# A change to a kernel

A Trainium2 kernel in raw Bass. Each change is traced through the code before it is run; then its result is given, and at the end why.

## The inputs

From the reference program:

~~~python
kernel_name = 'mk_perceiver_d1_seqx_r4_7c4dc3'
~~~

The reference program's inputs, by name, type and shape:

~~~text
x: float32 [1, 128, 256]
ctx_1024: float32 [1, 12544, 256]
L0_xattn_Wq: float32 [256, 256]
L0_xattn_bq: float32 [256]
L0_xattn_Wk: float32 [256, 256]
L0_xattn_bk: float32 [256]
L0_xattn_Wv: float32 [256, 256]
L0_xattn_bv: float32 [256]
L0_attn_w_ln1: float32 [256]
L0_attn_w_ln2: float32 [256]
L0_attn_W_qkvz: float32 [256, 3072]
L0_attn_W_ba: float32 [256, 16]
L0_attn_conv_w: float32 [2048, 4]
L0_attn_dt_bias: float32 [8]
L0_attn_A_log: float32 [8]
L0_attn_gate_norm_w: float32 [128]
L0_attn_W_out: float32 [1024, 256]
L0_attn_W_router: float32 [256, 8]
L0_attn_W_gate_e: float32 [8, 256, 128]
L0_attn_W_up_e: float32 [8, 256, 128]
L0_attn_W_down_e: float32 [8, 128, 256]
L0_ffn_rw1: float32 [256, 1024]
L0_ffn_rb1: float32 [1024]
L0_ffn_rw2: float32 [1024, 8]
L0_ffn_rb2: float32 [8]
L0_ffn_W1: float32 [8, 256, 1024]
L0_ffn_b1: float32 [8, 1024]
L0_ffn_W2: float32 [8, 1024, 256]
L0_ffn_b2: float32 [8, 256]
~~~

## The kernel

This version passes the check below. Parts that the changes do not touch are left out, as marked.

~~~python
from contextlib import ExitStack
import concourse.bass as bass
from concourse import mybir
P = 128
T = 128
D = 256
DC = D // P
S = 12544
GT = 7
NG = S // P // GT
RING = 4
GK = GT * P
HALF = GK // 2
HK, HV = 4, 8
KEY, VAL = HK * P, HV * P
CONV = 2 * KEY + VAL
NCH = CONV // P
E = 8
FF = 1024
FC = FF // P
SLOTS = 4
LEVELS = 7
CHANNELS = (1, 0, 2, 3)
POOL_CHUNKS = 5
BLOCK_LEVEL = 5
V_LEVELS = (4, 5)
LN_EPS, RMS_EPS = 1e-5, 1e-6
NORM = 1.0 / 16.0
F32 = mybir.dt.float32
F32R = mybir.dt.float32r
U32 = mybir.dt.uint32
ALU = mybir.AluOpType
ACT = mybir.ActivationFunctionType
AX = mybir.AxisListType.X
def columns(sizes):
    at, out = 0, {}
    for name, n in sizes:
        out[name] = (at, at + n)
        at += n
    return out, at
EARLY, EARLY_N = columns([
# ... lines 42 to 47 left out
EARLY_CUTS = (0, EARLY["wq"][0], EARLY["wv"][0], EARLY_N)
LATE, LATE_USED = columns([
    ("qkvz", DC * (CONV + VAL)), ("ba", DC * 2 * HV), ("out", HV * D), ("gate", DC * E * P),
    ("up", DC * E * P), ("down", E * D), ("router", DC * E), ("rw1", DC * FF), ("rw2", FC * E)])
EXPERT_N = DC * FF + FC * D
LATE_PARTS = 10
FIRST_PARTS = 5
W_SLOTS = 2
PART_N = -(-LATE_USED // LATE_PARTS)
LATE_N = PART_N * LATE_PARTS
# ... lines 58 to 60 left out
def perceiver(nc, early, late, experts, ctx, ctx_T, bv, b2, out):
    with ExitStack() as stack:
        def sb(name, cols, dt=F32, rows=P):
            return stack.enter_context(nc.sbuf_tensor(name, [rows, cols], dt))
        def sem(name):
            return stack.enter_context(nc.semaphore(name))
        E_sb = sb("early_sb", EARLY_N)
        W_sb = sb("late_sb", LATE_N + W_SLOTS * EXPERT_N)
        with ExitStack() as overlay:
            w2_hi, h_hi = [overlay.enter_context(nc.sbuf_tensor(name, [P, cols], F32R)) for name, cols in
                           (("w2_hi", 2 * FC * D), ("h_hi", 2 * FF))]
        R1 = sb("ring", RING * GT * D)
        def parts(overlay, name, cols):
            return [overlay.enter_context(nc.sbuf_tensor(f"{name}_{part}", [P, cols], F32R)) for part in ("hi", "lo")]
# ... lines 75 to 77 left out
        with ExitStack() as overlay:
            PT = parts(overlay, "probsT", GK)
        with ExitStack() as overlay:
            w2_lo, h_lo = [overlay.enter_context(nc.sbuf_tensor(name, [P, cols], F32R)) for name, cols in
# ... lines 82 to 85 left out
        gateT = R2[0:E, 7168:7168 + P]
        b2_sb = sb("b2_sb", D, rows=E)
        psum = stack.enter_context(nc.psum_tensor("psum", [P, 8, 512], F32))
        bank = [psum[:, i, :] for i in range(8)]
        def early_at(name):
            a, b = EARLY[name]
            return E_sb[:, a:b]
        def late_at(name, **kw):
            a, b = LATE[name]
            return W_sb[:, a:b].rearrange("p (c n) -> p c n", **kw)
        x = early_at("x")
        ident = early_at("ident")
# ... lines 98 to 115 left out
        slots = [W_sb[:, LATE_N + j * EXPERT_N:LATE_N + (j + 1) * EXPERT_N] for j in range(W_SLOTS)]
# ... lines 117 to 119 left out
        G = R2[:, 4096:4096 + D]
# ... lines 121 to 123 left out
        AW = R1[:, 0:2048].rearrange("p (h a t) -> p h a t", h=HV, a=2)
        DT = R1[:, 2048:3072].rearrange("p (h t) -> p h t", h=HV)
        gstrict = R1[:, 3072:4096].rearrange("p (h t) -> p h t", h=HV)
        X = R1[:, 4096:5120].rearrange("p (h t) -> p h t", h=HV)
        Y = R1[:, 5120:6144].rearrange("p (h t) -> p h t", h=HV)
# ... lines 129 to 134 left out
        core = R2[:, 7168:8192].rearrange("p (h t) -> p h t", h=HV)
# ... lines 136 to 142 left out
        h32 = R1[:, 6144:7168].rearrange("p (c t) -> p c t", c=FC)
        hT = [part[:, :].rearrange("p (z c t) -> p z c t", z=2, c=FC) for part in (h_hi, h_lo)]
        w2 = [part[:, :].rearrange("p (z c n) -> p z c n", z=2, c=FC) for part in (w2_hi, w2_lo)]
        warm = sb("warm", P)
        xn = sb("xn", D)
        xT = sb("xT", D)
        QT = R2[:, 6784:7040]
        OT = R2[:, 7040:7296]
        scratch = R2[:, 7680:7936]
        hh = sb("hh", D)
        O = sb("O", D)
# ... lines 154 to 156 left out
        smalls, SMALL_N = columns([
            ("stats", 6), ("mv", 2), ("sd", 2), ("rs", 2), ("qb", 1), ("M", RING), ("mx", 1), ("nb", 2), ("dm", 2),
            ("al", 2), ("rowsum", 2), ("l", 1), ("rl", 1), ("w1p", DC), ("w2p", DC), ("negA", HV), ("beta", HV),
            ("u", HV), ("au", HV), ("sp", HV), ("g", HV), ("ba", 2 * HV), ("n2", 2 * HK), ("kap", HV), ("ki", HK), ("kn", HK), ("eq", HK),
            ("ms", HV), ("f", HV), ("lg", E), ("top", 8), ("w", 2), ("th", 1), ("idf", 8), ("e1", E), ("e2", E),
            ("route", E), ("gate", E), ("eps", 4), ("marks", 8), ("spare", 2)])
        sm = sb("smalls", SMALL_N)
        topi = sb("topi", 8, U32)
        def s_(name, a=0, b=None):
            lo, hi = smalls[name]
            return sm[:, lo + a:(hi if b is None else lo + b)]
        names = """early_in tables_in rows_in late_in out_done
            consts_set warm_set eps_set
            late2_in wqk_in dve_chain act_chain pool_chain conv_v steps_zeroed y_free mx_done l_done out_ready y_ident
            ln_var ln_sd ln_xn ln_T ln_xT q_ready q_done g_ready g_done bv_ready
            ctx_hi ctx_lo probsT_hi scores_ready max_ready exp_done alpha_done probs_transposed probsT_lo pv_done acc_done
            o_T o_copied att_ready
            var1_done sd1_done xz_done xz_T xz_copied_dve xz_copied_act x2_copied_act ba_done ba_read u_ready ln1p_done rates_done gs_done
            proj_bank tap0_done conv_done silu_done z_done zs_done
            beta_done sq_done n2_done n2_read kn_in decay_done exp_decay dt_done gram_done aw_done vT_done bv_done
            y_init x_T x_init t_mm t_done ty_mm y_done delta_mm delta_done o_mm osq_done ms_done f_sd f_done core_dve core_act zo_done raw_v core_T coreT_done
            out_mm h_done hsd_done x2_done x2_T x2_copied_dve lg_mm th_in th_done gu_mm gact_done prod_done prod_T prodT_done
            moe_mm x3_done ln3_sd xf_done xf_T xf_copied r1_mm rel_dve rel_act sc_mm sc_in sc_th gate_done gate_T gateT_done b2_mm
            h_mm w2_hi_done w2_lo_pool w2_lo_dve h_act h_dve h_hi_done h_lo_done y_mm h0_done""".split()
        s = {n: sem(n) for n in names}
        ctx_in = [sem(f"ctx_in{r}") for r in range(RING)]
        ctxT_in = [sem(f"ctxT_in{r}") for r in range(RING)]
        x_done = [sem(f"x_done{r}") for r in range(2)]
        slot_in = [sem(f"slot_in{r}") for r in range(SLOTS)]
        def half(t, c):
            return t[:, c * P:(c + 1) * P]
        def block_pairs(bs):
            return [(slice(r, r + bs), slice(r + bs, r + 2 * bs)) for r in range(0, P, 2 * bs)]
        def slot_full(i, j):
            return i * 16 + 16
        def slot_w2(j):
            return slots[j][:, DC * FF:EXPERT_N].rearrange("p (c n) -> p c n", c=FC)
        block = stack.enter_context(nc.Block())
        @block.sync
        def _(sp):
            def early_part(i, done):
                at = slice(EARLY_CUTS[i], EARLY_CUTS[i + 1])
                sp.dma_start(E_sb[:, at], early[:, at]).then_inc(s[done], 16)
            early_part(0, "early_in")
            early_part(1, "wqk_in")
            sp.dma_start(bv_sb[:, :], bv).then_inc(s["rows_in"], 16)
            sp.dma_start(b2_sb[:, :], b2).then_inc(s["rows_in"], 16)
            ctx_g = ctx.rearrange("(p g t) d -> p g (t d)", p=P, g=NG)
            R1g = R1[:, :].rearrange("p (r n) -> p r n", r=RING)
            def group(g, r):
                sp.dma_start(R1g[:, r, :], ctx_g[:, g, :]).then_inc(ctx_in[r], 16)
            def part(i, done):
                sp.dma_start(W_sb[:, bass.ts(i, PART_N)], late[i, :, :]).then_inc(s[done], 16)
            def group_T(g, r):
                sp.dma_start(ringT[:, r].rearrange("p c k -> p (c k)"), ctx_T[g, :, :]).then_inc(ctxT_in[r], 16)
            def next_T(g, r):
                sp.wait_ge(s["scores_ready"], g + 1)
                group_T(g + RING, r)
            def next_N(g, r):
                sp.wait_ge(s["ctx_lo"], g + 1)
                group(g + RING, r)
            group_T(0, 0)
            group(0, 0)
            early_part(2, "tables_in")
            for r in range(1, RING):
                group_T(r, r)
                group(r, r)
            next_T(0, 0)
            for i in range(NG - RING):
                if i + 1 < NG - RING:
                    next_T(i + 1, (i + 1) % RING)
                next_N(i, i % RING)
                if i % 2 == 0:
                    part(i // 2, "late_in")
            for i in range(FIRST_PARTS, LATE_PARTS):
                part(i, "late2_in")
            sp.wait_ge(s["scores_ready"], NG)
            for j in range(SLOTS):
                if j == W_SLOTS:
                    sp.wait_ge(s["pv_done"], NG)
                sp.dma_start(slots[j], experts[j, :, :]).then_inc(slot_in[j], 16)
            for j in range(SLOTS):
                sp.wait_ge(s["y_mm"], j + 3)
                sp.dma_start(slots[j], experts[SLOTS + j, :, :]).then_inc(slot_in[j], 16)
            sp.wait_ge(s["out_ready"], 1)
            sp.dma_start(out, O[:, :]).then_inc(s["out_done"], 16)
            sp.wait_ge(s["out_done"], 16)
        @block.gpsimd
        def _(pool):
            nc.gpsimd.memset(warm[:, :], 1.0).then_inc(s["warm_set"], 1)
            nc.gpsimd.memset(s_("eps", 0, 1), LN_EPS).then_inc(s["eps_set"], 1)
            nc.gpsimd.memset(s_("eps", 1, 2), LN_EPS * RMS_EPS).then_inc(s["eps_set"], 1)
            nc.gpsimd.memset(s_("eps", 2, 3), RMS_EPS).then_inc(s["eps_set"], 1)
            nc.gpsimd.memset(s_("eps", 3, 4), 1.0).then_inc(s["eps_set"], 1)
            nc.gpsimd.memset(sixteenth[:, :], NORM).then_inc(s["consts_set"], 1)
            nc.gpsimd.memset(O[:, :], 0.0).then_inc(s["consts_set"], 1)
            nc.gpsimd.memset(s_("l"), 0.0).then_inc(s["consts_set"], 1)
            nc.gpsimd.memset(s_("M", 0, 1), -3e38).then_inc(s["consts_set"], 1)
            def ctx_lo_parts(g, r):
                pool.wait_ge(s["ctx_hi"], g + 1)
                nc.gpsimd.tensor_tensor(ctxNv[1][:, r % 2], ring[:, r], ctxNv[0][:, r % 2], ALU.subtract).then_inc(s["ctx_lo"], 1)
            with pool.Fori(0, 3) as i:
                for j in range(RING):
                    ctx_lo_parts(i * RING + j, j)
            for g in range(3 * RING, NG):
                ctx_lo_parts(g, g % RING)
            pool.wait_ge(s["pv_done"], NG)
            pool.wait_ge(s["early_in"], 16)
            nc.gpsimd.tensor_copy(Y, ident.rearrange("p (a t) -> p a t", a=1).to_broadcast([P, HV, P])).then_inc(s["y_ident"], 1)
            for i in range(2):
                nc.gpsimd.memset(steps[i], 0.0).then_inc(s["steps_zeroed"], 1)
            pool.wait_ge(s["tables_in"], 16)
            pool.wait_ge(s["rates_done"], 1)
            nc.gpsimd.tensor_tensor(gstrict, strict.rearrange("p (a t) -> p a t", a=1).to_broadcast([P, HV, T]),
                                    s_("g").rearrange("p (h t) -> p h t", t=1).to_broadcast([P, HV, T]), ALU.mult).then_inc(s["gs_done"], 1)
            for b in range(2):
                pool.wait_ge(s["exp_decay"], b + 1)
                d = DT[:, 4 * b:4 * b + 4, :]
                nc.gpsimd.tensor_tensor(d, d, tri.rearrange("p (a t) -> p a t", a=1).to_broadcast([P, 4, T]), ALU.mult).then_inc(s["dt_done"], 1)
            for b in range(2):
                pool.wait_ge(s["raw_v"], b + 1)
                chunks = slice(2 * HK + 4 * b, 2 * HK + 4 * b + 4)
                for d in range(4):
                    w = conv_w[:, chunks, 3 - d:4 - d].to_broadcast([P, 4, T - d])
                    product = qkvT[:, chunks, :] if d == 0 else tap[:, 4 * b:4 * b + 4, d:T]
                    nc.gpsimd.tensor_tensor(product, rawv[:, 4 * b:4 * b + 4, 0:T - d], w, ALU.mult).then_inc(s["pool_chain"], 1)
                    pool.wait_ge(s["pool_chain"], 6 * b + max(1, 2 * d))
                    if d > 0:
                        nc.gpsimd.tensor_tensor(qkvT[:, chunks, d:T], qkvT[:, chunks, d:T], product, ALU.add)\
                            .then_inc(s["conv_v" if d == 3 else "pool_chain"], 1)
                        pool.wait_ge(s["conv_v"] if d == 3 else s["pool_chain"], b + 1 if d == 3 else 6 * b + 2 * d + 1)
            for lv in range(3, LEVELS):
                pool.wait_ge(s["ty_mm"], 2 * (lv - 2))
                nc.gpsimd.memset(steps[lv % 2], 0.0).then_inc(s["steps_zeroed"], 1)
            with pool.Fori(0, E // SLOTS) as i:
                for j in range(SLOTS):
                    e = i * SLOTS + j
                    pool.wait_ge(s["w2_hi_done"], e + 1)
                    at = slice(0, POOL_CHUNKS)
                    nc.gpsimd.tensor_tensor(w2[1][:, j % 2, at], slot_w2(j)[:, at], w2[0][:, j % 2, at], ALU.subtract).then_inc(s["w2_lo_pool"], 1)
        @block.tensor
        def _(pe):
            def keep_warm(n):
                for _ in range(n):
                    nc.tensor.matmul(bank[7][:, 0:P], warm[:, :], warm[:, :], start=True, stop=True)
            def transposes(pairs, done):
                for o, i in pairs:
                    last = nc.tensor.transpose(o, i, ident)
                last.then_inc(done, 1)
            def wide(o, lhs, rhs, n=DC):
                for c in range(n):
                    last = nc.tensor.matmul(o, lhs(c), rhs(c), start=(c == 0), stop=(c == n - 1))
                return last
# ... lines 310 to 316 left out
            pe.wait_ge(s["consts_set"], 4)
            nc.tensor.matmul(bank[3][:, 0:D], sixteenth[:, :], bv_sb[:, :], start=True, stop=True).then_inc(s["bv_ready"], 1)
            pe.wait_ge(s["ln_xT"], 1)
            for m in range(DC):
# ... lines 321 to 325 left out
            a = EARLY["bk"][0]
            wide(bank[6][:, D:D + 1], lambda c: half(QT, c), lambda c: E_sb[:, a + c:a + c + 1]).then_inc(s["g_ready"], 1)
            def scores(g, r, filled, first=False):
                if not first:
                    pe.wait_ge(s["exp_done"], g - 1)
                pe.wait_ge(ctxT_in[r], filled)
                for hf in range(2):
                    last = wide(bank[2 * (r % 2) + hf][:, 0:HALF], lambda c: G[:, c * P:(c + 1) * P],
                                lambda c: ringT[:, r, c, hf * HALF:(hf + 1) * HALF])
                last.then_inc(s["scores_ready"], 1)
            def probs_transposes(g, first=False):
                pe.wait_ge(s["exp_done"], g + 1)
                if not first:
                    pe.wait_ge(s["probsT_lo"], g * 2)
                for q, tiles in ((0, range(0, 4)), (1, range(4, 7))):
                    transposes([(bank[4 + q][:, (t % 4) * P:(t % 4 + 1) * P], probs[:, t * P:(t + 1) * P]) for t in tiles],
                               s["probs_transposed"])
            def attend(g, r):
                pe.wait_ge(s["acc_done"], g + 1)
                pe.wait_ge(s["ctx_lo"], g + 1)
                terms = [(t, a, b) for tiles in (range(4), range(4, GT)) for a, b in ((0, 0), (1, 0), (0, 1)) for t in tiles]
                for i, (t, a, b) in enumerate(terms):
                    if i == 0:
                        pe.wait_ge(s["probsT_lo"], g * 2 + 1)
                    if i == 4 * 3:
                        pe.wait_ge(s["probsT_lo"], g * 2 + 2)
                    last = nc.tensor.matmul(bank[6 + r % 2][:, 0:D], probsT[a][:, t, :], ctxNv[b][:, r % 2, t, :],
                                            start=(i == 0), stop=(i == len(terms) - 1))
                last.then_inc(s["pv_done"], 1)
# ... lines 355 to 380 left out
            def project(i):
                for k in range(4):
                    n = 4 * CHANNELS[i] + k
                    last = wide(bank[1 + i][:, k * P:(k + 1) * P], lambda c: w_qkvz[:, c, n * P:(n + 1) * P], lambda c: half(xT, c))
                last.then_inc(s["proj_bank"], 1)
            def project_z(b):
                wide(bank[5 + b][:, :], lambda c: half(xT, c),
                     lambda c: w_qkvz[:, c, CONV + 512 * b:CONV + 512 * (b + 1)]).then_inc(s["z_done"], 1)
# ... lines 389 to 401 left out
            def lengths(first):
                for c in range(first, first + HK):
                    last = nc.tensor.matmul(bank[0][:, c:c + 1], squares[:, c, :], ones[:, 0:1], start=True, stop=True)
                last.then_inc(s["n2_done"], 1)
            def gram(k, other):
                o = bank[1 + k // 2][:, (k % 2) * 256 + other * P:(k % 2) * 256 + (other + 1) * P]
                return nc.tensor.matmul(o, qkvT[:, HK + k, :], qkvT[:, HK + k if other == 0 else k, :], start=True, stop=True)
# ... lines 409 to 482 left out
            def core_transposes(b):
                pe.wait_ge(s["core_dve"], b + 1)
                pe.wait_ge(s["core_act"], b + 1)
                transposes([(bank[3 + b][:, k * P:(k + 1) * P], core[:, 4 * b + k, :]) for k in range(4)], s["core_T"])
            def project_out(heads):
                pe.wait_ge(s["coreT_done"], heads[0] // 4 + 1)
                for h in heads:
                    last = nc.tensor.matmul(bank[0][:, 0:D], coreT[:, h, :], w_out[:, h, :], start=(h == 0), stop=(h == HV - 1))
                return last
# ... lines 492 to 502 left out
            pe.wait_ge(s["late2_in"], 16 * (LATE_PARTS - FIRST_PARTS))
            wide(bank[1][:, D:D + E], lambda c: half(xT, c), lambda c: w_router[:, c, :]).then_inc(s["lg_mm"], 1)
            def gate_up(b, o, w):
                wide(bank[o + b][:, :], lambda c: half(xT, c), lambda c: w[:, c, 512 * b:512 * (b + 1)]).then_inc(s["gu_mm"], 1)
            def products(b):
                pe.wait_ge(s["prod_done"], 4 * b + 4)
                transposes([(bank[3 + b][:, k * P:(k + 1) * P], prod[:, 4 * b + k, :]) for k in range(4)], s["prod_T"])
            def downs(experts):
                pe.wait_ge(s["prodT_done"], experts[0] // 4 + 1)
                for e in experts:
                    last = nc.tensor.matmul(bank[0][:, 0:D], prodT[:, e, :], w_down[:, e, :], start=(e == 0), stop=(e == E - 1))
                return last
# ... lines 515 to 531 left out
                if n % 2:
                    last.then_inc(s["r1_mm"], 1)
            for n in range(FC):
                if n % 4 == 0:
                    pe.wait_ge(s["rel_dve"], n // 4 + 1)
                if n % 4 == 2:
                    pe.wait_ge(s["rel_act"], n // 4 + 1)
                last = nc.tensor.matmul(bank[0][:, D:D + E], relT[:, n, :], rw2[:, n, :], start=(n == 0), stop=(n == FC - 1))
            last.then_inc(s["sc_mm"], 1)
            def hidden(i, j):
                w1 = slots[j][:, 0:DC * FF].rearrange("p (c n) -> p c n", c=DC)
                pe.wait_ge(slot_in[j], slot_full(i, j))
                for b in range(2):
                    for k in range(4):
                        n = 4 * b + k
                        last = wide(bank[3 + 2 * (j % 2) + b][:, k * P:(k + 1) * P], lambda c: w1[:, c, n * P:(n + 1) * P], lambda c: half(xT, c))
                    last.then_inc(s["h_mm"], 1)
            def output(i, j):
                e = i * SLOTS + j
                pe.wait_ge(s["y_free"], e + 1)
                pe.wait_ge(s["w2_lo_pool"], e + 1)
                pe.wait_ge(s["w2_lo_dve"], e + 1)
                terms = [(n, a, b) for chunks in (range(4), range(4, FC)) for a, b in ((0, 0), (1, 0), (0, 1)) for n in chunks]
                for t, (n, a, b) in enumerate(terms):
                    if t % 12 == 0:
                        pe.wait_ge(s["h_lo_done"], e * 2 + (t // 12 + 3))
                    last = nc.tensor.matmul(bank[1 + j % 2][:, 0:D], hT[a][:, j % 2, n, :], w2[b][:, j % 2, n, :],
                                            start=(t == 0), stop=(t == len(terms) - 1))
                last.then_inc(s["y_mm"], 1)
            with pe.Fori(0, E // SLOTS) as i:
                hidden(i, 0)
                for j in range(SLOTS):
                    if j < SLOTS - 1:
                        hidden(i, j + 1)
                    output(i, j)
            pe.wait_ge(s["gate_done"], 1)
            nc.tensor.transpose(bank[7][0:E, 0:P], s_("gate"), ident).then_inc(s["gate_T"], 1)
            pe.wait_ge(s["gateT_done"], 1)
            nc.tensor.matmul(bank[0][:, 0:D], gateT[:, :], b2_sb[:, :], start=True, stop=True).then_inc(s["b2_mm"], 1)
        @block.scalar
        def _(act):
            chain = [0]
            def link(ins):
                chain[0] += 1
                ins.then_inc(s["act_chain"], 1)
                act.wait_ge(s["act_chain"], chain[0])
            act.wait_ge(s["eps_set"], 4)
            nc.scalar.activation(s_("spare", 0, 1), s_("eps", 3, 4), ACT.Sqrt).then_inc(s["act_chain"], 1)
            chain[0] += 1
            act.wait_ge(s["early_in"], 16)
            act.wait_ge(s["ln_var"], 1)
            nc.scalar.activation(s_("sd", 0, 1), s_("mv", 1, 2), ACT.Sqrt, bias=s_("eps", 0, 1)).then_inc(s["ln_sd"], 1)
            nc.scalar.activation(s_("negA"), early_at("A_log"), ACT.Exp)
            act.wait_ge(s["q_ready"], 1)
            a = EARLY["bq"][0]
            for m in range(DC):
                nc.scalar.activation(QT[:, m * P:(m + 1) * P], bank[5][:, m * P:(m + 1) * P], ACT.Identity,
                                     bias=E_sb[:, a + m:a + m + 1]).then_inc(s["q_done"], 1)
            def exps(g, r, first=False):
                act.wait_ge(s["max_ready"], g + 1)
                if not first:
                    act.wait_ge(s["probs_transposed"], g * 2)
                act.wait_ge(s["acc_done"], g + 1)
                b = r % 2
                nc.scalar.activation(probs[:, :].rearrange("p (z k) -> p z k", z=2), psum[:, 2 * b:2 * b + 2, 0:HALF], ACT.Exp,
                                     bias=s_("nb", b, b + 1), accum_out=s_("rowsum", b, b + 1)).then_inc(s["exp_done"], 1)
                nc.scalar.activation(s_("al", b, b + 1), s_("M", (r + 1) % RING, (r + 1) % RING + 1), ACT.Exp, scale=-1.0,
                                     bias=s_("M", r, r + 1)).then_inc(s["alpha_done"], 1)
            def ctx_hi_parts(g, r, filled, first=False):
                act.wait_ge(ctx_in[r], filled)
                if not first:
                    act.wait_ge(s["pv_done"], g - 1)
                nc.scalar.activation(ctxNv[0][:, r % 2], ring[:, r], ACT.Copy).then_inc(s["ctx_hi"], 1)
            def probs_hi_parts(g, first=False):
                if not first:
                    act.wait_ge(s["pv_done"], g)
                for q, tiles in ((0, 4), (1, 3)):
                    act.wait_ge(s["probs_transposed"], g * 2 + (q + 1))
                    nc.scalar.activation(probsT[0][:, 4 * q:4 * q + tiles, :], bank[4 + q][:, 0:tiles * P].rearrange("p (t q) -> p t q", q=T),
                                         ACT.Copy).then_inc(s["probsT_hi"], 1)
            ctx_hi_parts(0, 0, 16, first=True)
            ctx_hi_parts(1, 1, 16, first=True)
# ... lines 614 to 622 left out
            act.wait_ge(s["o_T"], 1)
            nc.scalar.activation(OT[:, :], bank[0][:, 0:D], ACT.Copy).then_inc(s["o_copied"], 1)
            act.wait_ge(s["var1_done"], 1)
            nc.scalar.activation(s_("sd", 1, 2), s_("mv", 1, 2), ACT.Sqrt, bias=s_("eps", 1, 2), scale=1.0 + RMS_EPS).then_inc(s["sd1_done"], 1)
            nc.scalar.activation(s_("sd", 0, 1), s_("mv", 1, 2), ACT.Sqrt, bias=s_("eps", 0, 1)).then_inc(s["sd1_done"], 1)
            act.wait_ge(s["xz_T"], 1)
            nc.scalar.activation(half(xT, 1), bank[6][:, 0:P], ACT.Copy, scale=s_("w1p", 1, 2)).then_inc(s["xz_copied_act"], 1)
            link(nc.scalar.activation(s_("spare", 1, 2), s_("eps", 3, 4), ACT.Exp))
            act.wait_ge(s["tables_in"], 16)
# ... lines 632 to 658 left out
            def silu_v(b):
                act.wait_ge(s["conv_v"], b + 1)
                at = slice(2 * HK + 4 * b, 2 * HK + 4 * b + 4)
                nc.scalar.activation(qkvT[:, at, :], qkvT[:, at, :], ACT.Silu).then_inc(s["silu_done"], 1)
            def copy_x(lv):
                act.wait_ge(s["x_T"], 2 * lv + 1)
                nc.scalar.activation(X[:, 0:4, :], bank[3][:, :].rearrange("p (h t) -> p h t", h=4), ACT.Copy).then_inc(x_done[0], 1)
# ... lines 666 to 682 left out
            for b in range(2):
                act.wait_ge(s["delta_mm"], b + 1)
                nc.scalar.activation(delta[:, 4 * b:4 * b + 4, :], bank[3 + b][:, :].rearrange("p (h t) -> p h t", h=4), ACT.Copy).then_inc(s["delta_done"], 1)
            act.wait_ge(s["o_mm"], 1)
            nc.scalar.activation(squares[:, 0:4, :], bank[5][:, :].rearrange("p (h t) -> p h t", h=4), ACT.Square).then_inc(s["osq_done"], 1)
# ... lines 688 to 704 left out
            act.wait_ge(s["x2_T"], 1)
            nc.scalar.activation(half(xT, 1), bank[2][:, 0:P], ACT.Copy, scale=s_("w2p", 1, 2)).then_inc(s["x2_copied_act"], 1)
            link(nc.scalar.activation(scratch[:, :], hh[:, :], ACT.Square, accum_out=s_("sd", 0, 1)))
            nc.scalar.activation(s_("sd", 1, 2), s_("sd", 0, 1), ACT.Sqrt, scale=1.0 / D, bias=s_("eps", 2, 3)).then_inc(s["hsd_done"], 1)
            act.wait_ge(s["th_in"], 1)
            nc.scalar.activation(s_("th"), s_("dm", 0, 1), ACT.Tanh, scale=0.5).then_inc(s["th_done"], 1)
# ... lines 711 to 715 left out
            for b in range(2):
                act.wait_ge(s["prod_T"], b + 1)
                nc.scalar.activation(prodT[:, 4 * b:4 * b + 4, :], bank[3 + b][:, :].rearrange("p (h t) -> p h t", h=4), ACT.Copy).then_inc(s["prodT_done"], 1)
            act.wait_ge(s["x3_done"], 1)
            nc.scalar.activation(s_("sd", 0, 1), s_("mv", 1, 2), ACT.Sqrt, bias=s_("eps", 0, 1)).then_inc(s["ln3_sd"], 1)
            a = EARLY["rb1"][0]
            for i in (1, 3):
                act.wait_ge(s["r1_mm"], i + 1)
                for n in (2 * i, 2 * i + 1):
                    last = nc.scalar.activation(relT[:, n, :], half(bank[3 + i], n % 2), ACT.Relu, bias=E_sb[:, a + n:a + n + 1])
                last.then_inc(s["rel_act"], 1)
            act.wait_ge(s["sc_in"], 1)
            nc.scalar.activation(s_("th"), s_("dm", 0, 1), ACT.Tanh, scale=0.5).then_inc(s["sc_th"], 1)
            a = EARLY["b1"][0]
            act.wait_ge(s["moe_mm"], 1)
            with act.Fori(0, E // SLOTS) as i:
                for j in range(SLOTS):
                    e = i * SLOTS + j
                    act.wait_ge(slot_in[j], slot_full(i, j))
                    act.wait_ge(s["y_mm"], e + 1)
                    nc.scalar.activation(w2[0][:, j % 2], slot_w2(j), ACT.Copy).then_inc(s["w2_hi_done"], 1)
                    act.wait_ge(s["h_mm"], e * 2 + 1)
                    act.wait_ge(s["h_lo_done"], e * 2 + 1)
                    for k in range(4):
                        last = nc.scalar.activation(h32[:, k, :], bank[3 + 2 * (j % 2)][:, k * P:(k + 1) * P], ACT.Relu,
                                                    bias=E_sb[:, bass.ds(i * (SLOTS * FC) + (a + j * FC + k), 1)])
                    last.then_inc(s["h_act"], 1)
                    act.wait_ge(s["h_act"], e + 1)
                    nc.scalar.activation(hT[0][:, j % 2, 0:4, :], h32[:, 0:4, :], ACT.Copy).then_inc(s["h_hi_done"], 1)
                    act.wait_ge(s["h_dve"], e + 1)
                    nc.scalar.activation(hT[0][:, j % 2, 4:8, :], h32[:, 4:8, :], ACT.Copy).then_inc(s["h_hi_done"], 1)
            act.wait_ge(s["gate_T"], 1)
            nc.scalar.activation(gateT[:, :], bank[7][0:E, 0:P], ACT.Copy).then_inc(s["gateT_done"], 1)
        @block.vector
        def _(dve):
            V = nc.vector
            chain = [0]
            def link(ins):
                chain[0] += 1
                ins.then_inc(s["dve_chain"], 1)
                dve.wait_ge(s["dve_chain"], chain[0])
            def moments(t):
                link(V.bn_stats(s_("stats"), t))
                return V.bn_aggr(s_("mv"), s_("stats"))
            V.memset(s_("marks", 0, 1), 0.0).then_inc(s["y_free"], 2)
            V.memset(s_("marks", 1, 2), 0.0).then_inc(s["y_mm"], 2)
            V.memset(s_("marks", 5, 6), 0.0).then_inc(s["h_lo_done"], 2)
            V.memset(s_("marks", 2, 3), 0.0).then_inc(s["acc_done"], 2)
            dve.wait_ge(s["early_in"], 16)
            moments(x).then_inc(s["ln_var"], 1)
            dve.wait_ge(s["ln_sd"], 1)
            link(V.reciprocal(s_("rs", 0, 1), s_("sd", 0, 1)))
            V.tensor_scalar(xn[:, :], x, s_("mv", 0, 1), s_("rs", 0, 1), ALU.subtract, ALU.mult).then_inc(s["ln_xn"], 1)
            V.tensor_scalar(s_("w1p"), early_at("w_ln1"), 1.0, None, ALU.add).then_inc(s["dve_chain"], 1)
            V.tensor_scalar(s_("w2p"), early_at("w_ln2"), 1.0, None, ALU.add).then_inc(s["dve_chain"], 1)
            chain[0] += 2
            dve.wait_ge(s["ln_T"], 1)
            V.tensor_copy(xT[:, :], bank[4][:, 0:D]).then_inc(s["ln_xT"], 1)
            dve.wait_ge(s["bv_ready"], 1)
            V.tensor_tensor(xb[:, :], bank[3][:, 0:D], x, ALU.add).then_inc(s["g_done"], 1)
            dve.wait_ge(s["g_ready"], 1)
            V.tensor_copy(s_("qb"), bank[6][:, D:D + 1]).then_inc(s["g_done"], 1)
# ... lines 778 to 780 left out
            def maxima(g, r):
                b = r % 2
                dve.wait_ge(s["scores_ready"], g + 1)
                V.tensor_reduce(s_("mx"), psum[:, 2 * b:2 * b + 2, 0:HALF], mybir.AxisListType.XY, ALU.max).then_inc(s["mx_done"], 1)
                dve.wait_ge(s["mx_done"], g * 2 + 1)
                new = s_("M", (r + 1) % RING, (r + 1) % RING + 1)
                V.tensor_scalar(new, s_("mx"), s_("qb"), s_("M", r, r + 1), ALU.add, ALU.max).then_inc(s["mx_done"], 1)
                dve.wait_ge(s["mx_done"], g * 2 + 2)
                V.tensor_scalar(s_("nb", b, b + 1), new, -1.0, s_("qb"), ALU.mult, ALU.add).then_inc(s["max_ready"], 1)
            def accumulate(g, b):
                dve.wait_ge(s["pv_done"], g + 1)
                dve.wait_ge(s["acc_done"], g + 2)
                V.scalar_tensor_tensor(O[:, :], O[:, :], s_("al", b, b + 1), bank[6 + b][:, 0:D], ALU.mult, ALU.add).then_inc(s["acc_done"], 1)
            def sums(g, b, first=False):
                dve.wait_ge(s["exp_done"], g + 1)
                dve.wait_ge(s["alpha_done"], g + 1)
                if not first:
                    dve.wait_ge(s["l_done"], g)
                V.tensor_scalar(s_("l"), s_("l"), s_("al", b, b + 1), s_("rowsum", b, b + 1), ALU.mult, ALU.add).then_inc(s["l_done"], 1)
            def probs_lo_parts(g):
                for q, tiles in ((0, 4), (1, 3)):
                    dve.wait_ge(s["probsT_hi"], g * 2 + (q + 1))
                    V.tensor_tensor(probsT[1][:, 4 * q:4 * q + tiles, :], bank[4 + q][:, 0:tiles * P].rearrange("p (t q) -> p t q", q=T),
                                    probsT[0][:, 4 * q:4 * q + tiles, :], ALU.subtract).then_inc(s["probsT_lo"], 1)
            maxima(0, 0)
            maxima(1, 1)
# ... lines 807 to 839 left out
            link(V.scalar_tensor_tensor(s_("sp"), s_("u"), 0.0, s_("au"), ALU.max, ALU.add))
            V.scalar_tensor_tensor(s_("g"), s_("sp"), -1.0, s_("negA"), ALU.mult, ALU.mult).then_inc(s["rates_done"], 1)
            def taps(i):
                dve.wait_ge(s["tap0_done"], i + 1)
                for d in (1, 2, 3):
                    for k in range(4):
                        n = 4 * CHANNELS[i] + k
                        last = V.scalar_tensor_tensor(qkvT[:, n, d:T], bank[1 + i][:, k * P:(k + 1) * P - d], conv_w[:, n, 3 - d:4 - d],
                                                      qkvT[:, n, d:T], ALU.mult, ALU.add)
                        last.then_inc(s["conv_done" if d == 3 and k == 3 else "dve_chain"], 1)
                    chain[0] += 4 if d < 3 else 3
                    dve.wait_ge(s["dve_chain"], chain[0])
# ... lines 852 to 887 left out
                def first(t, b, z):
                    return t[:, 4 * b:4 * b + 4, :].rearrange("p h (n z w) -> p h n z w", z=2, w=bs)[:, :, :, z, :]
                def four(t):
                    return t.rearrange("p (h n w) -> p h n w", h=4, w=bs)
# ... lines 892 to 916 left out
            for b in range(2):
# ... lines 918 to 935 left out
                chain[0] += 1
            dve.wait_ge(s["h0_done"], 1)
            dve.wait_ge(s["out_mm"], 1)
            V.tensor_tensor(hh[:, :], bank[0][:, 0:D], h0[:, :], ALU.add).then_inc(s["h_done"], 1)
            dve.wait_ge(s["h_done"], 1)
            dve.wait_ge(s["x2_T"], 1)
            V.tensor_scalar(half(xT, 0), bank[1][:, 0:P], s_("w2p", 0, 1), None, ALU.mult).then_inc(s["x2_copied_dve"], 1)
            dve.wait_ge(s["hsd_done"], 1)
            V.reciprocal(s_("rs", 0, 1), s_("sd", 1, 2)).then_inc(s["x2_done"], 1)
            dve.wait_ge(s["x2_done"], 1)
            link(V.tensor_tensor(xh[:, :], x1[:, :], hh[:, :], ALU.add))
            def gates(out, half_tanh, tanh_done, scale):
                link(V.max(s_("top"), s_("lg")))
                link(V.max_index(topi[:, :], s_("top"), s_("lg")))
                V.tensor_scalar(s_("dm", 0, 1), s_("top", 0, 1), s_("top", 1, 2), scale, ALU.subtract, ALU.mult).then_inc(s[half_tanh], 1)
                link(V.tensor_copy(s_("idf"), topi[:, :]))
                link(V.tensor_scalar(s_("e1"), early_at("iota"), s_("idf", 0, 1), None, ALU.is_equal))
                link(V.tensor_scalar(s_("e2"), early_at("iota"), s_("idf", 1, 2), None, ALU.is_equal))
                dve.wait_ge(s[tanh_done], 1)
                link(V.tensor_scalar(s_("w", 0, 1), s_("th"), 0.5, 0.5, ALU.mult, ALU.add))
                link(V.tensor_scalar(s_("w", 1, 2), s_("th"), -0.5, 0.5, ALU.mult, ALU.add))
                link(V.tensor_scalar(s_("e1"), s_("e1"), s_("w", 0, 1), None, ALU.mult))
                return V.scalar_tensor_tensor(out, s_("e2"), s_("w", 1, 2), s_("e1"), ALU.mult, ALU.add)
# ... lines 959 to 973 left out
            link(V.reciprocal(s_("rs", 0, 1), s_("sd", 0, 1)))
            V.tensor_scalar(xn[:, :], O[:, :], s_("mv", 0, 1), s_("rs", 0, 1), ALU.subtract, ALU.mult).then_inc(s["xf_done"], 1)
            dve.wait_ge(s["xf_T"], 1)
            V.tensor_copy(xT[:, :], bank[1][:, 0:D]).then_inc(s["xf_copied"], 1)
            a = EARLY["rb1"][0]
            for i in (0, 2):
                dve.wait_ge(s["r1_mm"], i + 1)
                for n in (2 * i, 2 * i + 1):
                    last = V.tensor_scalar(relT[:, n, :], half(bank[3 + i], n % 2), E_sb[:, a + n:a + n + 1], 0.0, ALU.add, ALU.max)
                last.then_inc(s["rel_dve"], 1)
            dve.wait_ge(s["sc_mm"], 1)
            link(V.tensor_tensor(s_("lg"), bank[0][:, D:D + E], early_at("rb2"), ALU.add))
            gates(s_("gate"), "sc_in", "sc_th", 1.0).then_inc(s["gate_done"], 1)
            dve.wait_ge(s["gate_done"], 1)
            a = EARLY["b1"][0]
            gcol = smalls["gate"][0]
            def add_output(i, j):
                e = i * SLOTS + j
                dve.wait_ge(s["y_mm"], e + 3)
                dve.wait_ge(s["y_free"], e + 2)
                V.scalar_tensor_tensor(O[:, :], bank[1 + j % 2][:, 0:D], sm[:, bass.ds(i * SLOTS + (gcol + j), 1)], O[:, :], ALU.mult, ALU.add)\
                    .then_inc(s["y_free"], 1)
            with dve.Fori(0, E // SLOTS) as i:
                for j in range(SLOTS):
                    e = i * SLOTS + j
                    at = slice(POOL_CHUNKS, FC)
                    dve.wait_ge(s["w2_hi_done"], e + 1)
                    V.tensor_tensor(w2[1][:, j % 2, at], slot_w2(j)[:, at], w2[0][:, j % 2, at], ALU.subtract).then_inc(s["w2_lo_dve"], 1)
                    dve.wait_ge(s["h_mm"], e * 2 + 2)
                    dve.wait_ge(s["h_lo_done"], e * 2 + 2)
                    for k in range(4, FC):
                        last = V.tensor_scalar(h32[:, k, :], bank[4 + 2 * (j % 2)][:, (k - 4) * P:(k - 3) * P],
                                               E_sb[:, bass.ds(i * (SLOTS * FC) + (a + j * FC + k), 1)], 0.0, ALU.add, ALU.max)
                    last.then_inc(s["h_dve"], 1)
                    for b in range(2):
                        at = slice(4 * b, 4 * b + 4)
                        dve.wait_ge(s["h_hi_done"], e * 2 + (b + 1))
                        V.tensor_tensor(hT[1][:, j % 2, at, :], h32[:, at, :], hT[0][:, j % 2, at, :], ALU.subtract).then_inc(s["h_lo_done"], 1)
                    if j > 0:
                        add_output(i, j - 1)
                add_output(i, SLOTS - 1)
            dve.wait_ge(s["y_free"], E + 2)
            dve.wait_ge(s["b2_mm"], 1)
            V.tensor_tensor(O[:, :], bank[0][:, 0:D], O[:, :], ALU.add).then_inc(s["out_ready"], 1)
def _chunks(w):
    k, n = w.shape
    return w.reshape(k // P, P, n).transpose(1, 0, 2).reshape(P, -1)
def _constants():
    import numpy as np
    s, t = np.arange(P)[:, None], np.arange(P)[None, :]
    out = {
        "ident": (s == t), "tri": (s <= t), "strict": (s > t),
        "m0": (s == 2 * np.arange(P // 2)[None, :]),
# ... lines 1027 to 1035 left out
def kernel(**inputs):
# ... lines 1037 to 1041 left out
    def rows(v):
        return np.broadcast_to(v[None, :], (P, v.shape[0]))
    def cols(v):
        return v.reshape(-1, P).T
# ... lines 1046 to 1056 left out
    def by_input(w):
        return w.transpose(1, 0, 2).reshape(w.shape[1], -1)
    w1, w2 = a["L0_ffn_W1"], a["L0_ffn_W2"]
    experts = np.stack([np.concatenate([_chunks(w1[k]), _chunks(w2[k])], axis=1) for k in range(E)])
# ... lines 1061 to 1075 left out
    args = [nc.dram_tensor(k, v.shape, mybir.dt.from_np(v.dtype), kind="ExternalInput").ap() for k, v in arrays.items()]
    args.append(nc.dram_tensor("out_0", (1, T, D), F32, kind="ExternalOutput").ap().rearrange("b t d -> (b t) d"))
# ... lines 1078 to 1081 left out
~~~

## The check

Each version is built for the chip and then run in the instruction-level simulator with its race detector on. The run must end, and the outputs must be finite and agree with the reference within bounds. A version can fail by a data race, a semaphore race, a deadlock, NaN or inf, wrong values, a read of memory that it has not written, or a refusal by the build. The simulator fills memory that was never written with NaN and refuses most reads of bytes that still belong to an earlier tile. The race detector takes semaphore waits and drains, with what follows from them, as order. Queue order serves between TensorE's matmuls and transposes, except in the row-tile case below; on another engine it does not order a compute instruction's write after an earlier compute instruction's read, whatever the distance. It also counts as data races, when nothing orders them, two engines on one PSUM bank and 32-partition quadrant, reads included; two matmuls from different row tiles of one tiling mode into one bank and quadrant; and two Pool instructions in which different Q7 cores both read or both write the same 16 partitions, the cores being counted from each operand's start partition. A wait on an engine's compute instruction covers its earlier compute instructions. Most reads of SBUF or PSUM bytes last written under another tensor's name are refused, padding included.

## Change 1, to the kernel above

~~~diff
--- before.py
+++ after.py
@@ -24,6 +24,7 @@
 POOL_CHUNKS = 5
 BLOCK_LEVEL = 5
 V_LEVELS = (4, 5)
+HIDDEN_BANKS = ((3, 4), (5, 6), (0, 7))
 LN_EPS, RMS_EPS = 1e-5, 1e-6
 NORM = 1.0 / 16.0
 F32 = mybir.dt.float32
@@ -177,20 +178,25 @@
             y_init x_T x_init t_mm t_done ty_mm y_done delta_mm delta_done o_mm osq_done ms_done f_sd f_done core_dve core_act zo_done raw_v core_T coreT_done
             out_mm h_done hsd_done x2_done x2_T x2_copied_dve lg_mm th_in th_done gu_mm gact_done prod_done prod_T prodT_done
             moe_mm x3_done ln3_sd xf_done xf_T xf_copied r1_mm rel_dve rel_act sc_mm sc_in sc_th gate_done gate_T gateT_done b2_mm
-            h_mm w2_hi_done w2_lo_pool w2_lo_dve h_act h_dve h_hi_done h_lo_done y_mm h0_done""".split()
+            h_mm w2_hi_done w2_lo_pool w2_lo_dve h_act h_dve h_hi_done h_lo_done y_mm h0_done b2_added""".split()
         s = {n: sem(n) for n in names}
         ctx_in = [sem(f"ctx_in{r}") for r in range(RING)]
         ctxT_in = [sem(f"ctxT_in{r}") for r in range(RING)]
         x_done = [sem(f"x_done{r}") for r in range(2)]
-        slot_in = [sem(f"slot_in{r}") for r in range(SLOTS)]
+        w1_in = [sem(f"w1_in{r}") for r in range(SLOTS)]
+        w2_in = [sem(f"w2_in{r}") for r in range(SLOTS)]
         def half(t, c):
             return t[:, c * P:(c + 1) * P]
         def block_pairs(bs):
             return [(slice(r, r + bs), slice(r + bs, r + 2 * bs)) for r in range(0, P, 2 * bs)]
-        def slot_full(i, j):
-            return i * 16 + 16
-        def slot_w2(j):
-            return slots[j][:, DC * FF:EXPERT_N].rearrange("p (c n) -> p c n", c=FC)
+        def slot_full(e):
+            return e // SLOTS * 16 + 16
+        def slot_w1(e):
+            return slots[e % SLOTS][:, 0:DC * FF].rearrange("p (c n) -> p c n", c=DC)
+        def slot_w2(e):
+            return slots[e % SLOTS][:, DC * FF:EXPERT_N].rearrange("p (c n) -> p c n", c=FC)
+        def hidden_bank(e, b):
+            return bank[HIDDEN_BANKS[e % 3][b]]
         block = stack.enter_context(nc.Block())
         @block.sync
         def _(sp):
@@ -209,6 +215,12 @@
                 sp.dma_start(W_sb[:, bass.ts(i, PART_N)], late[i, :, :]).then_inc(s[done], 16)
             def group_T(g, r):
                 sp.dma_start(ringT[:, r].rearrange("p c k -> p (c k)"), ctx_T[g, :, :]).then_inc(ctxT_in[r], 16)
+            def expert_w1(e):
+                at = slice(0, DC * FF)
+                sp.dma_start(slots[e % SLOTS][:, at], experts[e, :, at]).then_inc(w1_in[e % SLOTS], 16)
+            def expert_w2(e):
+                at = slice(DC * FF, EXPERT_N)
+                sp.dma_start(slots[e % SLOTS][:, at], experts[e, :, at]).then_inc(w2_in[e % SLOTS], 16)
             def next_T(g, r):
                 sp.wait_ge(s["scores_ready"], g + 1)
                 group_T(g + RING, r)
@@ -234,10 +246,14 @@
             for j in range(SLOTS):
                 if j == W_SLOTS:
                     sp.wait_ge(s["pv_done"], NG)
-                sp.dma_start(slots[j], experts[j, :, :]).then_inc(slot_in[j], 16)
-            for j in range(SLOTS):
-                sp.wait_ge(s["y_mm"], j + 3)
-                sp.dma_start(slots[j], experts[SLOTS + j, :, :]).then_inc(slot_in[j], 16)
+                expert_w1(j)
+                expert_w2(j)
+            for e in range(SLOTS, E):
+                sp.wait_ge(s["h_mm"], 2 * (e - SLOTS) + 2)
+                expert_w1(e)
+                sp.wait_ge(s["w2_lo_pool"], e - SLOTS + 1)
+                sp.wait_ge(s["w2_lo_dve"], e - SLOTS + 1)
+                expert_w2(e)
             sp.wait_ge(s["out_ready"], 1)
             sp.dma_start(out, O[:, :]).then_inc(s["out_done"], 16)
             sp.wait_ge(s["out_done"], 16)
@@ -288,12 +304,10 @@
             for lv in range(3, LEVELS):
                 pool.wait_ge(s["ty_mm"], 2 * (lv - 2))
                 nc.gpsimd.memset(steps[lv % 2], 0.0).then_inc(s["steps_zeroed"], 1)
-            with pool.Fori(0, E // SLOTS) as i:
-                for j in range(SLOTS):
-                    e = i * SLOTS + j
-                    pool.wait_ge(s["w2_hi_done"], e + 1)
-                    at = slice(0, POOL_CHUNKS)
-                    nc.gpsimd.tensor_tensor(w2[1][:, j % 2, at], slot_w2(j)[:, at], w2[0][:, j % 2, at], ALU.subtract).then_inc(s["w2_lo_pool"], 1)
+            for e in range(E):
+                pool.wait_ge(s["w2_hi_done"], e + 1)
+                at = slice(0, POOL_CHUNKS)
+                nc.gpsimd.tensor_tensor(w2[1][:, e % 2, at], slot_w2(e)[:, at], w2[0][:, e % 2, at], ALU.subtract).then_inc(s["w2_lo_pool"], 1)
         @block.tensor
         def _(pe):
             def keep_warm(n):
@@ -538,16 +552,15 @@
                     pe.wait_ge(s["rel_act"], n // 4 + 1)
                 last = nc.tensor.matmul(bank[0][:, D:D + E], relT[:, n, :], rw2[:, n, :], start=(n == 0), stop=(n == FC - 1))
             last.then_inc(s["sc_mm"], 1)
-            def hidden(i, j):
-                w1 = slots[j][:, 0:DC * FF].rearrange("p (c n) -> p c n", c=DC)
-                pe.wait_ge(slot_in[j], slot_full(i, j))
+            def hidden(e):
+                w1 = slot_w1(e)
+                pe.wait_ge(w1_in[e % SLOTS], slot_full(e))
                 for b in range(2):
                     for k in range(4):
                         n = 4 * b + k
-                        last = wide(bank[3 + 2 * (j % 2) + b][:, k * P:(k + 1) * P], lambda c: w1[:, c, n * P:(n + 1) * P], lambda c: half(xT, c))
+                        last = wide(hidden_bank(e, b)[:, k * P:(k + 1) * P], lambda c: w1[:, c, n * P:(n + 1) * P], lambda c: half(xT, c))
                     last.then_inc(s["h_mm"], 1)
-            def output(i, j):
-                e = i * SLOTS + j
+            def output(e):
                 pe.wait_ge(s["y_free"], e + 1)
                 pe.wait_ge(s["w2_lo_pool"], e + 1)
                 pe.wait_ge(s["w2_lo_dve"], e + 1)
@@ -555,19 +568,23 @@
                 for t, (n, a, b) in enumerate(terms):
                     if t % 12 == 0:
                         pe.wait_ge(s["h_lo_done"], e * 2 + (t // 12 + 3))
-                    last = nc.tensor.matmul(bank[1 + j % 2][:, 0:D], hT[a][:, j % 2, n, :], w2[b][:, j % 2, n, :],
+                    last = nc.tensor.matmul(bank[1 + e % 2][:, 0:D], hT[a][:, e % 2, n, :], w2[b][:, e % 2, n, :],
                                             start=(t == 0), stop=(t == len(terms) - 1))
                 last.then_inc(s["y_mm"], 1)
-            with pe.Fori(0, E // SLOTS) as i:
-                hidden(i, 0)
-                for j in range(SLOTS):
-                    if j < SLOTS - 1:
-                        hidden(i, j + 1)
-                    output(i, j)
+            hidden(0)
+            hidden(1)
             pe.wait_ge(s["gate_done"], 1)
-            nc.tensor.transpose(bank[7][0:E, 0:P], s_("gate"), ident).then_inc(s["gate_T"], 1)
+            nc.tensor.transpose(bank[2][0:E, D:D + P], s_("gate"), ident).then_inc(s["gate_T"], 1)
+            pe.wait_ge(s["sc_in"], 1)
+            hidden(2)
             pe.wait_ge(s["gateT_done"], 1)
-            nc.tensor.matmul(bank[0][:, 0:D], gateT[:, :], b2_sb[:, :], start=True, stop=True).then_inc(s["b2_mm"], 1)
+            nc.tensor.matmul(bank[2][:, D:2 * D], gateT[:, :], b2_sb[:, :], start=True, stop=True).then_inc(s["b2_mm"], 1)
+            for e in range(E):
+                if 0 < e and e + 2 < E:
+                    hidden(e + 2)
+                if e == 1:
+                    pe.wait_ge(s["b2_added"], 1)
+                output(e)
         @block.scalar
         def _(act):
             chain = [0]
@@ -728,24 +745,23 @@
             nc.scalar.activation(s_("th"), s_("dm", 0, 1), ACT.Tanh, scale=0.5).then_inc(s["sc_th"], 1)
             a = EARLY["b1"][0]
             act.wait_ge(s["moe_mm"], 1)
-            with act.Fori(0, E // SLOTS) as i:
-                for j in range(SLOTS):
-                    e = i * SLOTS + j
-                    act.wait_ge(slot_in[j], slot_full(i, j))
-                    act.wait_ge(s["y_mm"], e + 1)
-                    nc.scalar.activation(w2[0][:, j % 2], slot_w2(j), ACT.Copy).then_inc(s["w2_hi_done"], 1)
-                    act.wait_ge(s["h_mm"], e * 2 + 1)
-                    act.wait_ge(s["h_lo_done"], e * 2 + 1)
-                    for k in range(4):
-                        last = nc.scalar.activation(h32[:, k, :], bank[3 + 2 * (j % 2)][:, k * P:(k + 1) * P], ACT.Relu,
-                                                    bias=E_sb[:, bass.ds(i * (SLOTS * FC) + (a + j * FC + k), 1)])
-                    last.then_inc(s["h_act"], 1)
-                    act.wait_ge(s["h_act"], e + 1)
-                    nc.scalar.activation(hT[0][:, j % 2, 0:4, :], h32[:, 0:4, :], ACT.Copy).then_inc(s["h_hi_done"], 1)
-                    act.wait_ge(s["h_dve"], e + 1)
-                    nc.scalar.activation(hT[0][:, j % 2, 4:8, :], h32[:, 4:8, :], ACT.Copy).then_inc(s["h_hi_done"], 1)
-            act.wait_ge(s["gate_T"], 1)
-            nc.scalar.activation(gateT[:, :], bank[7][0:E, 0:P], ACT.Copy).then_inc(s["gateT_done"], 1)
+            for e in range(E):
+                act.wait_ge(w2_in[e % SLOTS], slot_full(e))
+                act.wait_ge(s["y_mm"], e + 1)
+                nc.scalar.activation(w2[0][:, e % 2], slot_w2(e), ACT.Copy).then_inc(s["w2_hi_done"], 1)
+                act.wait_ge(s["h_mm"], e * 2 + 1)
+                act.wait_ge(s["h_lo_done"], e * 2 + 1)
+                for k in range(4):
+                    n = a + e * FC + k
+                    last = nc.scalar.activation(h32[:, k, :], hidden_bank(e, 0)[:, k * P:(k + 1) * P], ACT.Relu, bias=E_sb[:, n:n + 1])
+                last.then_inc(s["h_act"], 1)
+                act.wait_ge(s["h_act"], e + 1)
+                nc.scalar.activation(hT[0][:, e % 2, 0:4, :], h32[:, 0:4, :], ACT.Copy).then_inc(s["h_hi_done"], 1)
+                act.wait_ge(s["h_dve"], e + 1)
+                nc.scalar.activation(hT[0][:, e % 2, 4:8, :], h32[:, 4:8, :], ACT.Copy).then_inc(s["h_hi_done"], 1)
+                if e == 0:
+                    act.wait_ge(s["gate_T"], 1)
+                    nc.scalar.activation(gateT[:, :], bank[2][0:E, D:D + P], ACT.Copy).then_inc(s["gateT_done"], 1)
         @block.vector
         def _(dve):
             V = nc.vector
@@ -986,35 +1002,32 @@
             gates(s_("gate"), "sc_in", "sc_th", 1.0).then_inc(s["gate_done"], 1)
             dve.wait_ge(s["gate_done"], 1)
             a = EARLY["b1"][0]
-            gcol = smalls["gate"][0]
-            def add_output(i, j):
-                e = i * SLOTS + j
+            def add_output(e):
                 dve.wait_ge(s["y_mm"], e + 3)
                 dve.wait_ge(s["y_free"], e + 2)
-                V.scalar_tensor_tensor(O[:, :], bank[1 + j % 2][:, 0:D], sm[:, bass.ds(i * SLOTS + (gcol + j), 1)], O[:, :], ALU.mult, ALU.add)\
-                    .then_inc(s["y_free"], 1)
-            with dve.Fori(0, E // SLOTS) as i:
-                for j in range(SLOTS):
-                    e = i * SLOTS + j
-                    at = slice(POOL_CHUNKS, FC)
-                    dve.wait_ge(s["w2_hi_done"], e + 1)
-                    V.tensor_tensor(w2[1][:, j % 2, at], slot_w2(j)[:, at], w2[0][:, j % 2, at], ALU.subtract).then_inc(s["w2_lo_dve"], 1)
-                    dve.wait_ge(s["h_mm"], e * 2 + 2)
-                    dve.wait_ge(s["h_lo_done"], e * 2 + 2)
-                    for k in range(4, FC):
-                        last = V.tensor_scalar(h32[:, k, :], bank[4 + 2 * (j % 2)][:, (k - 4) * P:(k - 3) * P],
-                                               E_sb[:, bass.ds(i * (SLOTS * FC) + (a + j * FC + k), 1)], 0.0, ALU.add, ALU.max)
-                    last.then_inc(s["h_dve"], 1)
-                    for b in range(2):
-                        at = slice(4 * b, 4 * b + 4)
-                        dve.wait_ge(s["h_hi_done"], e * 2 + (b + 1))
-                        V.tensor_tensor(hT[1][:, j % 2, at, :], h32[:, at, :], hT[0][:, j % 2, at, :], ALU.subtract).then_inc(s["h_lo_done"], 1)
-                    if j > 0:
-                        add_output(i, j - 1)
-                add_output(i, SLOTS - 1)
-            dve.wait_ge(s["y_free"], E + 2)
-            dve.wait_ge(s["b2_mm"], 1)
-            V.tensor_tensor(O[:, :], bank[0][:, 0:D], O[:, :], ALU.add).then_inc(s["out_ready"], 1)
+                V.scalar_tensor_tensor(O[:, :], bank[1 + e % 2][:, 0:D], s_("gate", e, e + 1), O[:, :], ALU.mult, ALU.add)\
+                    .then_inc(s["y_free" if e < E - 1 else "out_ready"], 1)
+            for e in range(E):
+                at = slice(POOL_CHUNKS, FC)
+                dve.wait_ge(s["w2_hi_done"], e + 1)
+                V.tensor_tensor(w2[1][:, e % 2, at], slot_w2(e)[:, at], w2[0][:, e % 2, at], ALU.subtract).then_inc(s["w2_lo_dve"], 1)
+                dve.wait_ge(s["h_mm"], e * 2 + 2)
+                dve.wait_ge(s["h_lo_done"], e * 2 + 2)
+                for k in range(4, FC):
+                    n = a + e * FC + k
+                    last = V.tensor_scalar(h32[:, k, :], hidden_bank(e, 1)[:, (k - 4) * P:(k - 3) * P], E_sb[:, n:n + 1], 0.0, ALU.add, ALU.max)
+                last.then_inc(s["h_dve"], 1)
+                for b in range(2):
+                    at = slice(4 * b, 4 * b + 4)
+                    dve.wait_ge(s["h_hi_done"], e * 2 + (b + 1))
+                    V.tensor_tensor(hT[1][:, e % 2, at, :], h32[:, at, :], hT[0][:, e % 2, at, :], ALU.subtract).then_inc(s["h_lo_done"], 1)
+                if e == 0:
+                    dve.wait_ge(s["b2_mm"], 1)
+                    V.tensor_tensor(O[:, :], bank[2][:, D:2 * D], O[:, :], ALU.add).then_inc(s["b2_added"], 1)
+                    dve.wait_ge(s["b2_added"], 1)
+                else:
+                    add_output(e - 1)
+            add_output(E - 1)
 def _chunks(w):
     k, n = w.shape
     return w.reshape(k // P, P, n).transpose(1, 0, 2).reshape(P, -1)
~~~

### Trace

1. Hunks in the diff's order.
 - `HIDDEN_BANKS` holds three pairs of PSUM banks: (3,4), (5,6), (0,7).
 - `b2_added` is a new semaphore. `slot_in` splits into `w1_in` and `w2_in`, four each. The helpers take a flat `e`.
 - SP gains `expert_w1` and `expert_w2`, each moving half a slot. The reload waits change from `y_mm` to `h_mm`, `w2_lo_pool` and `w2_lo_dve`.
 - The Pool loop is unrolled.
 - PE: `hidden(e)` goes to three bank pairs and runs two experts ahead. The gate transpose and the b2 matmul move from the end to the front, into bank 2, columns 256 to 511.
 - ACT is unrolled, and the `gateT` copy moves to `e == 0`.
 - DVE is unrolled, adds b2 at `e == 0`, and the last `add_output` raises `out_ready`.

2. Indices. The old bias column `i * (SLOTS * FC) + (a + j * FC + k)` equals `a + e * FC + k`. SLOTS is even, so `e % 2` equals `j % 2`. `slot_full(e)` gives 16 for e = 0..3 and 32 for 4..7. `s_("gate", e, e + 1)` selects the same column as `gcol + j` at i*SLOTS. The semaphore list grows from 150 to 155, below the 256 on the core, of which some are reserved.

3. PE order by hand: hidden 0, hidden 1, transpose, hidden 2, b2, output 0; then hidden 3, wait `b2_added`, output 1; hidden 4, output 2; hidden 5, output 3; hidden 6, output 4; hidden 7, output 5; output 6; output 7. The condition `0 < e and e + 2 < E` covers e = 1..5, so each expert runs once and `h_mm` reaches 2e+2 after hidden(e).

4. Are the first bank uses free? Banks 3 to 6 held the r1 results. PE waits for `rel_dve` and `rel_act` up to 2 before the score matmuls, so both readers have finished before hidden 0 and 1. Bank 0 held the scores at `bank[0][:, D:D + E]`. DVE reads them in a linked instruction ahead of the `sc_in` increment, and PE waits on both `gate_done` and `sc_in` before hidden 2. Bank 7 has visible PE writes from `keep_warm`. Any earlier DVE or ACT reader is covered by `gate_done` and `rel_act`, since a wait covers that engine's earlier instructions.

5. Can hidden(3) overwrite banks 3 and 4 while expert 0 is still being read? PE first runs output(0), whose t = 12 wait is `h_lo_done >= 4`. The count starts at 2 and DVE adds two for expert 0. The second of those follows `h_hi_done >= 2`, so the ACT Relu reads of bank 3 are over, as are DVE's own bank 4 reads. Middle trip: hidden(5) uses the (0,7) pair of expert 2 after output(2) has waited for `h_lo_done` 8. Last trip: hidden(7) takes expert 4's (5,6) after output(4) has waited for 12. Each reuse is ordered.

6. Do concurrent engines ever share a bank? While PE writes hidden(e+2), ACT and DVE may be on e or e+1, which are different pairs of the three. Within one expert ACT reads the first bank after `h_mm >= 2e+1` while PE fills the second; DVE starts on the second after 2e+2. Outputs use banks 1 and 2 only, which no hidden pair contains.

7. Bank 2. The transpose writes `bank[2][0:E, D:D + P]` (columns 256..383) after `gate_done`. ACT reads it after `gate_T`; in between PE writes only banks 0 and 7. The b2 matmul waits for `gateT_done`. DVE reads after `b2_mm`; PE meanwhile writes bank 1 in output(0) and banks 3, 4 in hidden(3). Output(1) starts a group in bank 2, which would collide with DVE's read, but `pe.wait_ge(s["b2_added"], 1)` stands directly before it. The `start=True` clearing described on the Trainium skill's PSUM page touches no open group, since each group in bank 2 is complete before the next begins. Output(3) needs `y_free >= 4`, meaning add_output(1) has read bank 2.

8. Is `gateT` now written over live data? It is `R2[0:E, 7168:7296]`. The lo overlays w2_lo and h_lo have 4096 + 2048 = 6144 columns if laid from the start of R2, as the hi ones are against `h32 = R1[:, 6144:7168]`; their exact placement is in left-out lines. `core` occupies R2 7168..8191 and is written after the first slot loads were allowed (they wait only `scores_ready` and `pv_done`), so slots 2 and 3 cannot lie there in passing code. The placement of slots 2 and 3 is likewise unprinted. Earlier readers of that region are PE, DVE, ACT or Pool work ahead of `gate_T`. No printed line of the expert loop writes R2 at those columns, so nothing there disturbs the b2 operand.

9. SP reloads. w1 of expert 4 overwrites slot 0's first 2048 columns after `h_mm >= 2`, and only hidden(0) reads them. The w2 half is read by ACT, Pool and DVE; SP waits `w2_lo_pool >= 1` and `w2_lo_dve >= 1`, both downstream of `w2_hi_done`. For e = 7 the waits are `h_mm >= 8` and both lo counts at 4, i.e. expert 3. The Trainium skill's DMA page warns against two DMAs in flight on one semaphore. Here `w1_in[0]` gets its second 16 only after PE waited for the first 16, and `w2_in[0]` only after ACT did. No wait can be met by a mixed count.

10. Deadlock check. PE's transpose needs `gate_done`, which DVE raises before its loop. ACT needs hidden 0 and `h_dve` 1, which DVE gives without b2; then it copies gateT. PE runs b2, DVE adds it and proceeds to expert 1. DVE's `b2_mm` wait sits after its expert 0 `h_lo_done` increments, so output(0) is not held by it. SP's stall on w2_lo of expert 0 delays w1 of expert 5, needed only by hidden(5) after output(2). ACT's w2_hi for e = 2 needs `y_mm >= 3`, given by output(0). For hidden(7), w1(7) waits behind the lo parts of expert 2, which need output(0) only. No cycle appears.

11. Buffers shared by parity. ACT overwrites `w2[0][:, e % 2]` after `y_mm >= e + 1`, so output(e-2) is done; ACT's own `hT[0]` writes come after the same wait, and the Pool and DVE writes, `hT[1]` included, follow it through `w2_hi_done` and `h_hi_done`. `h32[0:4]` is rewritten after `h_lo_done >= 2e+1`, the 4:8 half after 2e+2, which cover ACT's own reads too.

12. The accumulator O. DVE's b2 add follows `gate_done`, then waits for its own `b2_added`. add_output(0) waits `y_free >= 2`, add_output(1) 3, add_output(7) 9 = 2 + 7 increments from experts 0 to 6. Expert 7 raises `out_ready` once, and SP stores after it. The removed waits, `y_free >= E + 2` and the final `b2_mm`, are replaced by this chain. Only the summation order changes.

13. Operands: no GpSimd access to PSUM; matmul outputs stay inside one bank; DVE takes a single PSUM tensor. Half-slot DMA rows are 2048 contiguous fp32, and slot halves were already sliced before. The b2_sb load wait lies in left-out lines; `rows_in` is far earlier.

14. Weighing: no fault was found. The riskiest new access is output(1) into bank 2 beside DVE's b2 read, closed by the `b2_added` wait; the next is hidden(3) into banks 3 and 4, closed by output(0)'s `h_lo_done` wait. The remaining doubt is the unprinted R2 and slot layout. The forecast is a pass.

Verdict before the run: it passes the check (chance of passing: 90 in 100).

### Result

The version passed the check. It also gave the right result on a Trainium2 chip.

## Why change 1 passed

A near version failed with a data race:

~~~text
PsumBankConflict: PSUM bank conflict (core 0): PE WRITE(psum) and the earlier DVE READ(psum) both use PSUM bank 2, partitions 0-31, and nothing orders them: the earlier instruction is DVE instruction #273 and engine PE is only synchronized with DVE instructions through #270.
Prior Instruction I-2260 : DVE TensorTensor wait:S[y_free]>=3 out=[dt.float32@O_set:[[256, 128], [1, 256]]] in=[dt.float32@psum_set+1280:[[4096, 128], [1, 256]], dt.float32@O_set:[[256, 128], [1, 256]]] op=AluOpType.add  update:S[b2_added]++1
[cut]
~~~

From that version to this one:

~~~diff
--- before.py
+++ after.py
@@ -578,10 +578,11 @@
             pe.wait_ge(s["sc_in"], 1)
             hidden(2)
-            output(0)
             pe.wait_ge(s["gateT_done"], 1)
             nc.tensor.matmul(bank[2][:, D:2 * D], gateT[:, :], b2_sb[:, :], start=True, stop=True).then_inc(s["b2_mm"], 1)
-            for e in range(1, E):
-                if e + 2 < E:
+            for e in range(E):
+                if 0 < e and e + 2 < E:
                     hidden(e + 2)
+                if e == 1:
+                    pe.wait_ge(s["b2_added"], 1)
                 output(e)
         @block.scalar
@@ -1021,11 +1022,10 @@
                     dve.wait_ge(s["h_hi_done"], e * 2 + (b + 1))
                     V.tensor_tensor(hT[1][:, e % 2, at, :], h32[:, at, :], hT[0][:, e % 2, at, :], ALU.subtract).then_inc(s["h_lo_done"], 1)
-                if e > 0:
-                    add_output(e - 1)
-                if e == 1:
+                if e == 0:
                     dve.wait_ge(s["b2_mm"], 1)
-                    dve.wait_ge(s["y_free"], 3)
                     V.tensor_tensor(O[:, :], bank[2][:, D:2 * D], O[:, :], ALU.add).then_inc(s["b2_added"], 1)
                     dve.wait_ge(s["b2_added"], 1)
+                else:
+                    add_output(e - 1)
             add_output(E - 1)
 def _chunks(w):
~~~

The tightest place is PSUM bank 2. It holds the b2 product in columns 256 to 511 and is also the output bank of every odd expert, `bank[1 + e % 2]`. PE must not write it in `output(1)` until DVE has read it. The rule, that two engines may not touch one PSUM bank and quadrant unordered, is in the message and the Trainium skill's PSUM page.

In the near version DVE added b2 in trip `e == 1`, after that trip's two `h_lo_done` increments and after `add_output(0)`. PE's `output(1)` waited only for `y_free` 2, the `w2_lo` counts and `h_lo_done` 5, then 6. None of these follows the b2 add. The message names that add, DVE #273, and says PE is synchronized only through #270. The writer is likely the first matmul of `output(1)`, and #270 likely the DVE instruction that raised `h_lo_done` to 5.

This version closes the gap twice. PE runs `pe.wait_ge(s["b2_added"], 1)` before `output(1)`. DVE's add now lies in trip 0, so the `h_lo_done` 5 that `output(1)` needs is raised after DVE itself waited for `b2_added`. Which of the two alone suffices was not run; by the code, either orders the pair.

The trace in hindsight. The forecast was right; step 7 decided it, naming the pair and the `b2_added` wait.

Step 2 is false: "The semaphore list grows from 150 to 155". The printed names are 135 before and 136 after; with the listed arrays the totals are 149 and 154, still below the 256 on the core, of which some are reserved.

Step 7 is false in "which would collide with DVE's read": with the add in trip 0, `h_lo_done` 5 already orders `output(1)` after it.

Step 8 rested on left-out layout lines for R2 and the slots, and step 13 on the left-out `b2_sb` wait. The pass settles both for the simulator, and the chip run gave the right result.

To carry over. When a side result is parked in a PSUM bank that a pipelined loop also writes, check that a wait of the first matmul into that bank follows the side result's read in the reader's own order, even where the columns are disjoint.
